# A change to a kernel

A Trainium2 kernel in raw Bass. Each change is traced through the code before it is run; then its result is given, and at the end why.

## The inputs

From the reference program:

~~~python
kernel_name = 'mk_adj_seq_d1_adj_r2_b36a2c'
~~~

The reference program's inputs, by name, type and shape:

~~~text
x: float32 [64, 128, 256]
adj: bool [64, 128, 128]
L0_gnn_ln1_g: float32 [256]
L0_gnn_ln1_b: float32 [256]
L0_gnn_ln2_g: float32 [256]
L0_gnn_ln2_b: float32 [256]
L0_gnn_Wq: float32 [256, 256]
L0_gnn_bq: float32 [256]
L0_gnn_Wk: float32 [256, 256]
L0_gnn_bk: float32 [256]
L0_gnn_Wv: float32 [256, 256]
L0_gnn_bv: float32 [256]
L0_gnn_Wo: float32 [256, 256]
L0_gnn_bo: float32 [256]
L0_gnn_W1: float32 [256, 1024]
L0_gnn_b1: float32 [1024]
L0_gnn_W2: float32 [1024, 256]
L0_gnn_b2: float32 [256]
~~~

## The kernel

This version passes the check below.

~~~python
from contextlib import ExitStack
import concourse.bass as bass
from concourse import mybir
F32 = mybir.dt.float32
F32R = mybir.dt.float32r
I32 = mybir.dt.int32
U8 = mybir.dt.uint8
ALU = mybir.AluOpType
ACT = mybir.ActivationFunctionType
P = 128
G = 4
HEADS = 8
EPS = 1e-5
MASKED = 1e30
RSQRT_GUESS = 1597463007.0
NEWTON = 3
RS_PARTS = 1 + NEWTON
RS_STEPS = 5 + 3 * NEWTON
BANK_COLS = 512
TA, TB, WA, WB = 4, 5, 6, 7
XT = 2
UP_BANKS = (WA, WB, TA, TB)
def wait(eng, sem, value):
    if isinstance(value, int) and value <= 0:
        return
    eng.wait_ge(sem, value)
def hold_for(eng, sem, value, passed):
    if isinstance(value, int):
        return wait(eng, sem, value)
    eng.wait_ge(sem, value)
    eng.sem_inc(passed, 1)
def graph_layer(nc, x, adj, ln1_g, ln1_b, ln2_g, ln2_b, Wq, bq, Wk, bk, Wv, bv, Wo, bo, W1, b1, W2, b2, out):
    B, S, H = x.shape
    FF = W1.shape[1]
    NG = B // G
    D = H // HEADS
    KC = H // P
    FC = FF // P
    R = P // D
    TOK = G * P
    SCALE = float(D) ** -0.5
    assert S == P and D == 32 and TOK == BANK_COLS and KC == 2
    with ExitStack() as ctx:
        def sb(name, shape, dt=F32):
            return ctx.enter_context(nc.sbuf_tensor(name, shape, dt))
        def sem(name):
            return ctx.enter_context(nc.semaphore(name))
        ps = ctx.enter_context(nc.psum_tensor("ps", [P, 8, BANK_COLS], F32))
        w_hi = sb("w_hi", [P, 4, KC, H], F32R)
        w_lo = sb("w_lo", [P, 4, KC, H], F32R)
        w1_hi = sb("w1_hi", [P, KC, FF], F32R)
        w1_lo = sb("w1_lo", [P, KC, FF], F32R)
        w2_hi = sb("w2_hi", [P, FC, H], F32R)
        w2_lo = sb("w2_lo", [P, FC, H], F32R)
        stage_a = sb("stage_a", [P, 4, KC, H])
        stage_b = sb("stage_b", [P, KC, FF])
        stage_c = sb("stage_c", [P, FC, H])
        g1c, b1c, g2c, b2c = (sb(n, [P, KC]) for n in ("g1c", "b1c", "g2c", "b2c"))
        bqkv = sb("bqkv", [P, 3, KC])
        bff = sb("bff", [P, FC])
        qkv_bias = sb("qkv_bias", [P, 3, KC])
        ff_bias = sb("ff_bias", [P, FC])
        v_bias_wide = sb("v_bias_wide", [P, KC, P])
        bo_row = sb("bo_row", [P, H])
        b2_row = sb("b2_row", [P, H])
        o_bias_row = sb("o_bias_row", [P, H])
        ident = sb("ident", [P, P])
        x_in = sb("x_in", [P, G, H])
        adj_in = sb("adj_in", [P, G, S], U8)
        mask = sb("mask", [P, G, S])
        x_res = sb("x_res", [P, G, H])
        x_hat = sb("x_hat", [P, G, H])
        xT_hi = sb("xT_hi", [P, KC, TOK], F32R)
        xT_lo = sb("xT_lo", [P, KC, TOK], F32R)
        qT = sb("qT", [P, KC, TOK])
        kT = sb("kT", [P, KC, TOK])
        v_sb = sb("v_sb", [P, G, H])
        masked = sb("masked", [P, 2, HEADS, S])
        row_max = sb("row_max", [P, 2, HEADS])
        neg_max = sb("neg_max", [P, 2, HEADS])
        prob = sb("prob", [P, 2, HEADS, S])
        row_sum = sb("row_sum", [P, 2, HEADS])
        inv_sum = sb("inv_sum", [P, 2, HEADS])
        prob_n = sb("prob_n", [P, 2, HEADS, S])
        pT = sb("pT", [P, HEADS, S])
        oT_hi = sb("oT_hi", [P, KC, P], F32R)
        oT_lo = sb("oT_lo", [P, KC, P], F32R)
        x2 = sb("x2", [P, G, H])
        x2_res = sb("x2_res", [P, G, H])
        x2_hat = sb("x2_hat", [P, G, H])
        x2T_hi = sb("x2T_hi", [P, KC, TOK], F32R)
        x2T_lo = sb("x2T_lo", [P, KC, TOK], F32R)
        h_f32 = sb("h_f32", [P, 2, TOK])
        h_hi = sb("h_hi", [P, FC, TOK], F32R)
        h_lo = sb("h_lo", [P, FC, TOK], F32R)
        y_out = sb("y_out", [P, G, H])
        st = [sb(f"st{n}", [P, G, 6]) for n in (1, 2)]
        mv = [sb(f"mv{n}", [P, G, 2]) for n in (1, 2)]
        neg_mu = [sb(f"neg_mu{n}", [P, G]) for n in (1, 2)]
        rstd = [sb(f"rstd{n}", [P, G]) for n in (1, 2)]
        rs_tmp = [[sb(f"rs_{t}{n}", [P, G]) for t in ("var_eps", "neg_half", "a")] for n in (1, 2)]
        half_bits = sb("half_bits", [P, G], I32)
        wa_in, wb_in, wc_in, vec_in = (sem(n) for n in ("wa_in", "wb_in", "wc_in", "vec_in"))
        x_loaded, adj_loaded, y_stored = (sem(n) for n in ("x_loaded", "adj_loaded", "y_stored"))
        ident_ready, bias_mm, bias_ready, wide_ready, orow_mm, orow_ready, w_ready, fold = (
            sem(n) for n in ("ident_ready", "bias_mm", "bias_ready", "wide_ready", "orow_mm", "orow_ready",
                             "w_ready", "fold"))
        pe_xT, pe_qk, pe_v, pe_score, pe_pT, pe_pv, pe_wo, pe_x2T, pe_w1, pe_w2 = (
            sem(n) for n in ("pe_xT", "pe_qk", "pe_v", "pe_score", "pe_pT", "pe_pv", "pe_wo", "pe_x2T",
                             "pe_w1", "pe_w2"))
        xT_hi_ok, qk_ok, exp_ok, x2T_hi_ok, h_f32_ok, h_hi_ok, pT_a_ok, oT_hi_ok = (
            sem(n) for n in ("xT_hi_ok", "qk_ok", "exp_ok", "x2T_hi_ok", "h_f32_ok", "h_hi_ok", "pT_a_ok",
                             "oT_hi_ok"))
        xT_lo_ok, v_ok, max_ok, neg_max_ok, inv_ok, x2T_lo_ok, h_lo_ok, pT_b_ok, oT_lo_ok, x2_ok, y_ok = (
            sem(n) for n in ("xT_lo_ok", "v_ok", "max_ok", "neg_max_ok", "inv_ok", "x2T_lo_ok", "h_lo_ok",
                             "pT_b_ok", "oT_lo_ok", "x2_ok", "y_ok"))
        stats_ok = [sem(f"stats{n}_ok") for n in (1, 2)]
        mv_ok = [sem(f"mv{n}_ok") for n in (1, 2)]
        rs_step = [sem(f"rs_step{n}") for n in (1, 2)]
        prob_n_ok, x_hat_ok, x_res_ok, x2_res_ok, x2_hat_ok, mask_ok = (
            sem(n) for n in ("prob_n_ok", "x_hat_ok", "x_res_ok", "x2_res_ok", "x2_hat_ok", "mask_ok"))
        pool_passed, dve_passed = sem("pool_passed"), sem("dve_passed")
        block = ctx.enter_context(nc.Block())
        @block.sync
        def _(sp):
            def load_group(i, first_graph):
                wait(sp, x_hat_ok, i * G)
                wait(sp, x_res_ok, i * G)
                wait(sp, mask_ok, i)
                sp.dma_start(x_in[:, :, :], x[bass.ds(first_graph, G)].rearrange("g p d -> p g d")).then_inc(x_loaded, 16)
                sp.dma_start(adj_in[:, :, :], adj[bass.ds(first_graph, G)].rearrange("g p d -> p g d")).then_inc(adj_loaded, 16)
            def store_group(m, first_graph):
                for j in range(G):
                    wait(sp, y_ok, 1 + m * G + (j + 1))
                    sp.dma_start(out[bass.ds(first_graph + j, 1)].rearrange("g p d -> p (g d)"),
                                 y_out[:, j, :]).then_inc(y_stored, 16)
            sp.sem_inc(y_stored, 1)
            sp.sem_inc(y_ok, 1)
            for n, w in enumerate((Wq, Wk, Wv, Wo)):
                sp.dma_start(stage_a[:, n, :, :], w.rearrange("(c p) n -> p c n", p=P)).then_inc(wa_in, 16)
            load_group(0, 0)
            sp.dma_start(stage_b[:, :, :], W1.rearrange("(c p) n -> p c n", p=P)).then_inc(wb_in, 16)
            sp.dma_start(stage_c[:, :, :], W2.rearrange("(c p) n -> p c n", p=P)).then_inc(wc_in, 16)
            load_group(1, G)
            with sp.Fori(1, NG - 1) as i:
                ahead = sp.snap(i * G + G)
                behind = [sp.snap(i * G - G + j) for j in range(G)]
                load_group(i + 1, ahead)
                for j in range(G):
                    sp.wait_ge(y_ok, 1 + i * G - G + (j + 1))
                    sp.dma_start(out[bass.ds(behind[j], 1)].rearrange("g p d -> p (g d)"),
                                 y_out[:, j, :]).then_inc(y_stored, 16)
            store_group(NG - 2, (NG - 2) * G)
            store_group(NG - 1, (NG - 1) * G)
            sp.wait_ge(y_stored, 1 + 16 * B)
        @block.tensor
        def _(pe):
            def split_mm(dst, pairs, before_lo=lambda: None):
                passes = [p for sh, sl, mh, ml in pairs for p in ((sh, mh), (sl, mh))]
                passes += [(sh, ml) for sh, sl, mh, ml in pairs]
                for n, (s, m) in enumerate(passes):
                    if n == 2 * len(pairs):
                        before_lo()
                    last = pe.matmul(dst, s, m, start=(n == 0), stop=(n == len(passes) - 1))
                return last
            def transpose_group(src, bank, done):
                for c in range(KC):
                    for j in range(G):
                        last = pe.transpose(ps[:, bank + c, j * P:(j + 1) * P], src[:, j, c * P:(c + 1) * P], ident[:, :])
                    last.then_inc(done, 1)
            def transpose_x(i):
                wait(pe, x_hat_ok, i * G + G)
                transpose_group(x_hat, XT, pe_xT)
            def q_k(i, products):
                for b in products:
                    n, c = divmod(b, KC)
                    cols = slice(c * P, (c + 1) * P)
                    if b == 0:
                        wait(pe, xT_hi_ok, i * KC + KC)
                        wait(pe, max_ok, i * G * KC)
                    split_mm(ps[:, b, :],
                             [(w_hi[:, n, k, cols], w_lo[:, n, k, cols], xT_hi[:, k, :], xT_lo[:, k, :])
                              for k in range(KC)], lambda: wait(pe, xT_lo_ok, i * KC + KC)).then_inc(pe_qk, 1)
            def values(i, graphs):
                for j in graphs:
                    if j == 0:
                        wait(pe, x2_ok, i * G)
                    if j == 1:
                        wait(pe, y_ok, 1 + i * G - G)
                    rows = slice(j * P, (j + 1) * P)
                    split_mm(ps[:, (WA, WB, TA, TB)[j], 0:H],
                             [(xT_hi[:, k, rows], xT_lo[:, k, rows], w_hi[:, 2, k, :], w_lo[:, 2, k, :])
                              for k in range(KC)]).then_inc(pe_v, 1)
            def scores(i, j):
                if j == 0:
                    wait(pe, qk_ok, i * 4 + 4)
                else:
                    wait(pe, max_ok, i * G * KC + j * KC)
                rows = slice(j * P, (j + 1) * P)
                for c in range(KC):
                    for r in range(R):
                        part = slice(r * D, (r + 1) * D)
                        last = pe.matmul(ps[:, r, c * P:(c + 1) * P], qT[part, c, rows], kT[part, c, rows],
                                         start=True, stop=True)
                last.then_inc(pe_score, 1)
            def transpose_probs(i, j):
                if j == 0:
                    wait(pe, v_ok, i * G + G)
                    wait(pe, h_hi_ok, i * FC)
                else:
                    wait(pe, oT_hi_ok, i * G + j)
                    wait(pe, oT_lo_ok, i * G + j)
                for c in range(KC):
                    wait(pe, prob_n_ok, i * G * KC + (j * KC + c + 1))
                    for r in range(R):
                        last = pe.transpose(ps[:, TA + c, r * P:(r + 1) * P], prob_n[:, j % 2, c * R + r, :], ident[:, :])
                    last.then_inc(pe_pT, 1)
            def attend(i, j):
                wait(pe, pT_a_ok, i * G + (j + 1))
                wait(pe, pT_b_ok, i * G + (j + 1))
                for c in range(KC):
                    for r in range(R):
                        h = c * R + r
                        last = pe.matmul(ps[r * D:(r + 1) * D, TA, c * P:(c + 1) * P], v_sb[:, j, h * D:(h + 1) * D],
                                         pT[:, h, :], start=True, stop=True)
                last.then_inc(pe_pv, 1)
            def project(i, j):
                wait(pe, oT_hi_ok, i * G + (j + 1))
                wait(pe, oT_lo_ok, i * G + (j + 1))
                wait(pe, x2_ok, i * G + j)
                split_mm(ps[:, WA, 0:H], [(oT_hi[:, k, :], oT_lo[:, k, :], w_hi[:, 3, k, :], w_lo[:, 3, k, :])
                                          for k in range(KC)]).then_inc(pe_wo, 1)
            def mlp_transpose(m, v_read):
                wait(pe, v_ok, v_read)
                wait(pe, x2_hat_ok, m * G + G)
                transpose_group(x2_hat, TA, pe_x2T)
            def mlp_up(m):
                wait(pe, x2T_hi_ok, m * KC + KC)
                for f in range(FC):
                    cols = slice(f * P, (f + 1) * P)
                    if f >= 4:
                        wait(pe, h_hi_ok, m * FC + (f - 3))
                    split_mm(ps[:, UP_BANKS[f % 4], :],
                             [(w1_hi[:, k, cols], w1_lo[:, k, cols], x2T_hi[:, k, :], x2T_lo[:, k, :])
                              for k in range(KC)], lambda: wait(pe, x2T_lo_ok, m * KC + KC)).then_inc(pe_w1, 1)
            def mlp_down(m, j, half=None):
                rows = slice(j * P, (j + 1) * P)
                passes = [p for f in range(FC) for p in ((h_hi[:, f, rows], w2_hi[:, f, :]),
                                                         (h_hi[:, f, rows], w2_lo[:, f, :]),
                                                         (h_lo[:, f, rows], w2_hi[:, f, :]))]
                first, end = {None: (0, 3 * FC), 0: (0, 3 * FC // 2), 1: (3 * FC // 2, 3 * FC)}[half]
                if first == 0:
                    wait(pe, h_hi_ok, m * FC + FC)
                    wait(pe, h_lo_ok, m * FC + FC)
                    wait(pe, y_ok, 1 + m * G + j)
                for n in range(first, end):
                    last = pe.matmul(ps[:, WB, 0:H], *passes[n], start=(n == 0), stop=(n == 3 * FC - 1))
                if end == 3 * FC:
                    last.then_inc(pe_w2, 1)
            def body(i, with_mlp, with_next):
                m = i - 1
                q_k(i, (0,))
                if with_mlp:
                    project(m, G - 1)
                q_k(i, (1, 2, 3))
                values(i, (0, 1))
                scores(i, 0)
                values(i, (2, 3))
                if with_mlp:
                    mlp_transpose(m, i * G + G)
                scores(i, 1)
                if with_mlp:
                    mlp_up(m)
                for j in range(G):
                    last = j == G - 1
                    if with_mlp and last:
                        mlp_down(m, j, 0)
                    transpose_probs(i, j)
                    if j >= 1:
                        project(i, j - 1)
                    if with_next and last:
                        transpose_x(i + 1)
                    if with_mlp:
                        mlp_down(m, j, 1 if last else None)
                    attend(i, j)
                    if j + 2 < G:
                        scores(i, j + 2)
            pe.wait_ge(wa_in, 64)
            pe.wait_ge(vec_in, 16 * 10)
            for n in range(3):
                for c in range(KC):
                    for k in range(KC):
                        pe.matmul(ps[:, 0, n * KC + c:n * KC + c + 1], stage_a[:, n, k, c * P:(c + 1) * P],
                                  b1c[:, k:k + 1], start=(k == 0), stop=(k == KC - 1))
            pe.wait_ge(wb_in, 16)
            for f in range(FC):
                for k in range(KC):
                    last = pe.matmul(ps[:, 0, 8 + f:9 + f], stage_b[:, k, f * P:(f + 1) * P], b2c[:, k:k + 1],
                                     start=(k == 0), stop=(k == KC - 1))
            last.then_inc(bias_mm, 1)
            pe.wait_ge(wide_ready, 1)
            for k in range(KC):
                last = pe.matmul(ps[:, 1, 0:H], v_bias_wide[:, k, :], stage_a[:, 3, k, :], start=(k == 0), stop=(k == KC - 1))
            last.then_inc(orow_mm, 1)
            pe.wait_ge(ident_ready, 2)
            pe.wait_ge(orow_ready, 1)
            pe.wait_ge(w_ready, 7)
            transpose_x(0)
            body(0, False, True)
            pe.wait_ge(w_ready, 11)
            with pe.Fori(1, NG - 1) as i:
                body(i, True, True)
            body(NG - 1, True, False)
            project(NG - 1, G - 1)
            mlp_transpose(NG - 1, NG * G)
            pe.wait_ge(x2_ok, NG * G)
            pe.wait_ge(y_ok, 1 + (NG - 1) * G)
            mlp_up(NG - 1)
            for j in range(G):
                mlp_down(NG - 1, j)
        @block.scalar
        def _(act):
            def copy_T(i, hi, bank, mm_done, done):
                for c in range(KC):
                    wait(act, mm_done, i * KC + (c + 1))
                    act.copy(hi[:, c, :], ps[:, bank + c, :]).then_inc(done, 1)
            def q_k(i):
                for n, dst in enumerate((qT, kT)):
                    for c in range(KC):
                        wait(act, pe_qk, i * 4 + (n * KC + c + 1))
                        act.activation(dst[:, c, :], ps[:, n * KC + c, :], ACT.Identity, bias=qkv_bias[:, n, c:c + 1],
                                       scale=(SCALE, 1.0)[n]).then_inc(qk_ok, 1)
            def exps(i, j, chunks=range(KC)):
                for c in chunks:
                    wait(act, neg_max_ok, i * G * KC + (j * KC + c + 1))
                    for h in range(c * R, (c + 1) * R):
                        last = act.activation(prob[:, j % 2, h, :], masked[:, j % 2, h, :], ACT.Exp,
                                              bias=neg_max[:, j % 2, h:h + 1], accum_out=row_sum[:, j % 2, h:h + 1])
                    last.then_inc(exp_ok, 1)
            def probs_T(i, j):
                wait(act, pe_pT, i * G * KC + (j * KC + 1))
                act.copy(pT[:, 0:R, :], ps[:, TA, :].rearrange("p (h q) -> p h q", h=R)).then_inc(pT_a_ok, 1)
            def attn_hi(i, j):
                wait(act, pe_pv, i * G + (j + 1))
                act.copy(oT_hi[:, :, :], ps[:, TA, 0:KC * P].rearrange("p (c q) -> p c q", c=KC)).then_inc(oT_hi_ok, 1)
            def gelus(m):
                for f in range(FC):
                    wait(act, pe_w1, m * FC + (f + 1))
                    if f >= 2:
                        wait(act, h_lo_ok, m * FC + (f - 1))
                    act.activation(h_f32[:, f % 2, :], ps[:, UP_BANKS[f % 4], :], ACT.Gelu,
                                   bias=ff_bias[:, f:f + 1]).then_inc(h_f32_ok, 1)
                    act.activation(h_hi[:, f, :], ps[:, UP_BANKS[f % 4], :], ACT.Gelu,
                                   bias=ff_bias[:, f:f + 1]).then_inc(h_hi_ok, 1)
            def body(i, with_mlp, with_next):
                q_k(i)
                exps(i, 0, (0,))
                if with_mlp:
                    copy_T(i - 1, x2T_hi, TA, pe_x2T, x2T_hi_ok)
                exps(i, 0, (1,))
                if with_mlp:
                    gelus(i - 1)
                for j in range(G):
                    probs_T(i, j)
                    if j + 1 < G:
                        exps(i, j + 1)
                    elif with_next:
                        copy_T(i + 1, xT_hi, XT, pe_xT, xT_hi_ok)
                    attn_hi(i, j)
            for t, src in ((g1c[:, :], ln1_g), (b1c[:, :], ln1_b), (g2c[:, :], ln2_g), (b2c[:, :], ln2_b), (bqkv[:, 0, :], bq),
                           (bqkv[:, 1, :], bk), (bqkv[:, 2, :], bv), (bff[:, :], b1)):
                act.dma_start(t, src.rearrange("(c p) -> p c", p=P), allow_slow_non_contiguous=True).then_inc(vec_in, 16)
            act.dma_start(bo_row[:, :], bo.partition_broadcast(P)).then_inc(vec_in, 16)
            act.dma_start(b2_row[:, :], b2.partition_broadcast(P)).then_inc(vec_in, 16)
            act.wait_ge(bias_ready, 3)
            copy_T(0, xT_hi, XT, pe_xT, xT_hi_ok)
            body(0, False, True)
            with act.Fori(1, NG - 1) as i:
                body(i, True, True)
            body(NG - 1, True, False)
            copy_T(NG - 1, x2T_hi, TA, pe_x2T, x2T_hi_ok)
            gelus(NG - 1)
        @block.vector
        def _(dve):
            def stats(ln, i, j, src):
                dve.bn_stats(st[ln][:, j, :], src[:, j, :]).then_inc(stats_ok[ln], 1)
                hold_for(dve, stats_ok[ln], i * G + (j + 1), dve_passed)
                dve.bn_aggr(mv[ln][:, j, :], st[ln][:, j, :]).then_inc(mv_ok[ln], 1)
            def rsqrt_var(ln, i, part):
                step = [0 if part == 0 else 5 + 3 * (part - 1)]
                def link(ins):
                    step[0] += 1
                    ins.then_inc(rs_step[ln], 1)
                    wait(dve, rs_step[ln], i * RS_STEPS + step[0])
                y, (ve, nh, a) = rstd[ln], rs_tmp[ln]
                if part == 0:
                    wait(dve, mv_ok[ln], i * G + G)
                    dve.tensor_scalar(neg_mu[ln][:, :], mv[ln][:, :, 0], -1.0, None, ALU.mult).then_inc(rs_step[ln], 1)
                    step[0] += 1
                    link(dve.tensor_scalar(ve[:, :], mv[ln][:, :, 1], EPS, None, ALU.add))
                    link(dve.tensor_scalar(half_bits[:, :], ve[:, :].bitcast(I32), 1, None, ALU.logical_shift_right))
                    link(dve.tensor_scalar(y[:, :].bitcast(I32), half_bits[:, :], -1.0, RSQRT_GUESS, ALU.mult, ALU.add))
                    link(dve.tensor_scalar(nh[:, :], ve[:, :], -0.5, None, ALU.mult))
                else:
                    link(dve.tensor_tensor(a[:, :], y[:, :], y[:, :], ALU.mult))
                    link(dve.tensor_tensor(a[:, :], a[:, :], nh[:, :], ALU.mult))
                    link(dve.scalar_tensor_tensor(out=y[:, :], in0=a[:, :], scalar=1.5, in1=y[:, :],
                                                  op0=ALU.add, op1=ALU.mult))
            def lo_T(i, lo, hi, bank, hi_ok, done):
                for c in range(KC):
                    wait(dve, hi_ok, i * KC + (c + 1))
                    dve.tensor_tensor(lo[:, c, :], ps[:, bank + c, :], hi[:, c, :], ALU.subtract).then_inc(done, 1)
            def values(i, graphs):
                for j in graphs:
                    wait(dve, pe_v, i * G + (j + 1))
                    dve.tensor_copy(v_sb[:, j, :], ps[:, (WA, WB, TA, TB)[j], 0:H]).then_inc(v_ok, 1)
            def maxima(i, j):
                if j == 0:
                    wait(dve, mask_ok, i + 1)
                hold_for(dve, pe_score, i * G + (j + 1), dve_passed)
                for c in range(KC):
                    for r in range(R):
                        h = c * R + r
                        last = dve.tensor_tensor_reduce(masked[:, j % 2, h, :], ps[:, r, c * P:(c + 1) * P], mask[:, j, :],
                                                        1.0, -3.0e38, ALU.add, ALU.max, row_max[:, j % 2, h:h + 1])
                    last.then_inc(max_ok, 1)
                    wait(dve, max_ok, i * G * KC + (j * KC + c + 1))
                    dve.tensor_scalar(neg_max[:, j % 2, c * R:(c + 1) * R], row_max[:, j % 2, c * R:(c + 1) * R], -1.0, None,
                                      ALU.mult).then_inc(neg_max_ok, 1)
            def inverse(i, j, c):
                wait(dve, exp_ok, i * G * KC + (j * KC + c + 1))
                hs = slice(c * R, (c + 1) * R)
                dve.reciprocal(inv_sum[:, j % 2, hs], row_sum[:, j % 2, hs]).then_inc(inv_ok, 1)
            def probs_T(i, j):
                wait(dve, pe_pT, i * G * KC + (j * KC + KC))
                dve.tensor_copy(pT[:, R:2 * R, :], ps[:, TB, :].rearrange("p (h q) -> p h q", h=R)).then_inc(pT_b_ok, 1)
            def attn_lo(i, j):
                wait(dve, oT_hi_ok, i * G + (j + 1))
                dve.tensor_tensor(oT_lo[:, :, :], ps[:, TA, 0:KC * P].rearrange("p (c q) -> p c q", c=KC),
                                  oT_hi[:, :, :], ALU.subtract).then_inc(oT_lo_ok, 1)
            def residual(i, j):
                wait(dve, pe_wo, i * G + (j + 1))
                if j == 0:
                    wait(dve, x_res_ok, i * G + G)
                    wait(dve, x2_hat_ok, i * G)
                    wait(dve, x2_res_ok, i * G)
                dve.tensor_tensor(x2[:, j, :], ps[:, WA, 0:H], x_res[:, j, :], ALU.add).then_inc(x2_ok, 1)
                wait(dve, x2_ok, i * G + (j + 1))
                stats(1, i, j, x2)
            def gelu_lo(m, meanwhile=lambda f: None):
                for f in range(FC):
                    wait(dve, h_hi_ok, m * FC + (f + 1))
                    dve.tensor_tensor(h_lo[:, f, :], h_f32[:, f % 2, :], h_hi[:, f, :], ALU.subtract).then_inc(h_lo_ok, 1)
                    meanwhile(f)
            def finish(m, j):
                wait(dve, pe_w2, m * G + (j + 1))
                wait(dve, x2_res_ok, m * G + (j + 1))
                wait(dve, y_stored, 1 + m * G * 16)
                dve.tensor_tensor(y_out[:, j, :], ps[:, WB, 0:H], x2_res[:, j, :], ALU.add).then_inc(y_ok, 1)
            def ln1_stats(i, j):
                if j == 0:
                    wait(dve, x_loaded, (i + 1) * 16)
                    wait(dve, x_hat_ok, i * G)
                stats(0, i, j, x_in)
            def next_ln1(i, f):
                if f < G:
                    ln1_stats(i + 1, f)
                else:
                    rsqrt_var(0, i + 1, f - G)
            def body(i, with_mlp, with_next):
                m = i - 1
                if with_mlp:
                    residual(m, G - 1)
                    for part in range(RS_PARTS):
                        rsqrt_var(1, m, part)
                values(i, (0, 1))
                maxima(i, 0)
                values(i, (2, 3))
                if with_mlp:
                    lo_T(m, x2T_lo, x2T_hi, TA, x2T_hi_ok, x2T_lo_ok)
                maxima(i, 1)
                for c in range(KC):
                    inverse(i, 0, c)
                meanwhile = (lambda f: next_ln1(i, f)) if with_next else (lambda f: None)
                if with_mlp:
                    gelu_lo(m, meanwhile)
                else:
                    for f in range(FC):
                        meanwhile(f)
                for j in range(G):
                    last = j == G - 1
                    probs_T(i, j)
                    if j >= 1:
                        residual(i, j - 1)
                    if last:
                        if with_next:
                            lo_T(i + 1, xT_lo, xT_hi, XT, xT_hi_ok, xT_lo_ok)
                        attn_lo(i, j)
                        if with_mlp:
                            finish(m, j)
                    else:
                        inverse(i, j + 1, 0)
                        if with_mlp:
                            finish(m, j)
                        inverse(i, j + 1, 1)
                        attn_lo(i, j)
                    if j + 2 < G:
                        maxima(i, j + 2)
            for j in range(G):
                ln1_stats(0, j)
            for part in range(RS_PARTS):
                rsqrt_var(0, 0, part)
            dve.wait_ge(wa_in, 64)
            dve.wait_ge(vec_in, 16 * 10)
            for n in range(3):
                for k in range(KC):
                    dve.tensor_scalar(w_hi[:, n, k, :], stage_a[:, n, k, :], g1c[:, k:k + 1], None, ALU.mult).then_inc(fold, 1)
            dve.tensor_copy(w_hi[:, 3, :, :], stage_a[:, 3, :, :]).then_inc(fold, 1)
            dve.wait_ge(fold, 7)
            for n in range(3):
                for k in range(KC):
                    dve.scalar_tensor_tensor(out=w_lo[:, n, k, :], in0=stage_a[:, n, k, :], scalar=g1c[:, k:k + 1],
                                             in1=w_hi[:, n, k, :], op0=ALU.mult, op1=ALU.subtract).then_inc(w_ready, 1)
            dve.tensor_tensor(w_lo[:, 3, :, :], stage_a[:, 3, :, :], w_hi[:, 3, :, :], ALU.subtract).then_inc(w_ready, 1)
            dve.wait_ge(bias_mm, 1)
            dve.tensor_tensor(qkv_bias[:, :, :], ps[:, 0, 0:3 * KC].rearrange("p (n c) -> p n c", n=3), bqkv[:, :, :],
                              ALU.add).then_inc(bias_ready, 1)
            dve.tensor_tensor(ff_bias[:, :], ps[:, 0, 8:8 + FC], bff[:, :], ALU.add).then_inc(bias_ready, 1)
            dve.wait_ge(bias_ready, 2)
            dve.tensor_scalar(qkv_bias[:, 0, :], qkv_bias[:, 0, :], SCALE, None, ALU.mult).then_inc(bias_ready, 1)
            dve.tensor_copy(v_bias_wide[:, :, :], qkv_bias[:, 2, :].unsqueeze(2).broadcast_to([P, KC, P])).then_inc(wide_ready, 1)
            dve.wait_ge(orow_mm, 1)
            dve.tensor_tensor(o_bias_row[:, :], ps[:, 1, 0:H], bo_row[:, :], ALU.add).then_inc(orow_ready, 1)
            dve.wait_ge(wb_in, 16)
            for k in range(KC):
                dve.tensor_scalar(w1_hi[:, k, :], stage_b[:, k, :], g2c[:, k:k + 1], None, ALU.mult).then_inc(fold, 1)
            dve.wait_ge(wc_in, 16)
            for k in range(2):
                half = slice(k * FC // 2, (k + 1) * FC // 2)
                dve.tensor_copy(w2_hi[:, half, :], stage_c[:, half, :]).then_inc(fold, 1)
            dve.wait_ge(fold, 11)
            for k in range(KC):
                dve.scalar_tensor_tensor(out=w1_lo[:, k, :], in0=stage_b[:, k, :], scalar=g2c[:, k:k + 1],
                                         in1=w1_hi[:, k, :], op0=ALU.mult, op1=ALU.subtract).then_inc(w_ready, 1)
            for k in range(2):
                half = slice(k * FC // 2, (k + 1) * FC // 2)
                dve.tensor_tensor(w2_lo[:, half, :], stage_c[:, half, :], w2_hi[:, half, :], ALU.subtract).then_inc(w_ready, 1)
            lo_T(0, xT_lo, xT_hi, XT, xT_hi_ok, xT_lo_ok)
            body(0, False, True)
            with dve.Fori(1, NG - 1) as i:
                body(i, True, True)
            body(NG - 1, True, False)
            residual(NG - 1, G - 1)
            for part in range(RS_PARTS):
                rsqrt_var(1, NG - 1, part)
            lo_T(NG - 1, x2T_lo, x2T_hi, TA, x2T_hi_ok, x2T_lo_ok)
            gelu_lo(NG - 1)
            for j in range(G):
                finish(NG - 1, j)
        @block.gpsimd
        def _(pool):
            def hold(sem, value):
                hold_for(pool, sem, value, pool_passed)
            def make_mask(i):
                hold(adj_loaded, (i + 1) * 16)
                hold(max_ok, i * G * KC)
                nc.gpsimd.tensor_scalar(mask[:, :, :], adj_in[:, :, :], MASKED, -MASKED, ALU.mult, ALU.add).then_inc(mask_ok, 1)
            def apply_ln(ln, i, dst, src, done):
                hold(rs_step[ln], (i + 1) * RS_STEPS)
                for j in range(G):
                    nc.gpsimd.tensor_scalar(dst[:, j, :], src[:, j, :], neg_mu[ln][:, j:j + 1], rstd[ln][:, j:j + 1],
                                            ALU.add, ALU.mult).then_inc(done, 1)
            def ln1(i):
                hold(pe_xT, i * KC)
                apply_ln(0, i, x_hat, x_in, x_hat_ok)
            def add_o_bias(i, j):
                wait(pool, x2_ok, i * G + (j - G + 1))
                nc.gpsimd.tensor_tensor(x_res[:, j, :], x_in[:, j, :], o_bias_row[:, :], ALU.add).then_inc(x_res_ok, 1)
            def normalise(i, j):
                for c in range(KC):
                    wait(pool, inv_ok, i * G * KC + (j * KC + c + 1))
                    hs = slice(c * R, (c + 1) * R)
                    nc.gpsimd.tensor_tensor(prob_n[:, j % 2, hs, :], prob[:, j % 2, hs, :],
                                            inv_sum[:, j % 2, hs].unsqueeze(2).broadcast_to([P, R, S]), ALU.mult).then_inc(prob_n_ok, 1)
            def add_b2(i, j):
                wait(pool, x2_ok, i * G + (j + 1))
                wait(pool, y_ok, 1 + i * G + (j - G + 1))
                nc.gpsimd.tensor_tensor(x2_res[:, j, :], x2[:, j, :], b2_row[:, :], ALU.add).then_inc(x2_res_ok, 1)
            def body(i, with_next):
                normalise(i, 0)
                normalise(i, 1)
                if with_next:
                    ln1(i + 1)
                normalise(i, 2)
                add_b2(i, 0)
                if with_next:
                    add_o_bias(i + 1, 0)
                normalise(i, 3)
                if with_next:
                    make_mask(i + 1)
                for j in range(1, G):
                    add_b2(i, j)
                    if with_next:
                        add_o_bias(i + 1, j)
                hold(pe_x2T, i * KC)
                apply_ln(1, i, x2_hat, x2, x2_hat_ok)
            nc.gpsimd.memset(ident[:, :], 0.0).then_inc(ident_ready, 1)
            pool.wait_ge(ident_ready, 1)
            nc.gpsimd.affine_select(out=ident[:, :], in_=ident[:, :], compare_op=ALU.not_equal, fill=1.0, base=0,
                                    pattern=[[-1, P]], channel_multiplier=1).then_inc(ident_ready, 1)
            ln1(0)
            make_mask(0)
            pool.wait_ge(orow_ready, 1)
            for j in range(G):
                add_o_bias(0, j)
            body(0, True)
            with pool.Fori(1, NG - 1) as i:
                body(i, True)
            body(NG - 1, False)
_INS = ["x", "adj"] + ["L0_gnn_" + n for n in ("ln1_g", "ln1_b", "ln2_g", "ln2_b", "Wq", "bq", "Wk", "bk", "Wv", "bv",
                                               "Wo", "bo", "W1", "b1", "W2", "b2")]
def kernel(**inputs):
    import numpy as _np
    import concourse.bacc as _bacc
    from concourse import mybir as _mybir
    from concourse.bass_utils import run_bass_kernel_spmd as _run
    nc = _bacc.Bacc("TRN2", target_bir_lowering=False, num_devices=1)
    arrays, args = {}, []
    for name in _INS:
        a = _np.ascontiguousarray(inputs[name])
        arrays[f"in_{name}"] = a
        args.append(nc.dram_tensor(f"in_{name}", a.shape, _mybir.dt.from_np(a.dtype), kind="ExternalInput").ap())
    out = nc.dram_tensor("out_0", arrays["in_x"].shape, _mybir.dt.float32, kind="ExternalOutput").ap()
    graph_layer(nc, *args, out)
    r = _run(nc, [arrays], core_ids=[0])
    return r.results[0]["out_0"]
~~~

## The check

Each version is built for the chip and then run in the instruction-level simulator with its race detector on. The run must end, and the outputs must be finite and agree with the reference within bounds. A version can fail by a data race, a semaphore race, a deadlock, NaN or inf, wrong values, a read of memory that it has not written, or a refusal by the build. The simulator fills memory that was never written with NaN and refuses most reads of bytes that still belong to an earlier tile. The race detector takes semaphore waits and drains, with what follows from them, as order. Queue order serves between TensorE's matmuls and transposes, except in the row-tile case below; on another engine it does not order a compute instruction's write after an earlier compute instruction's read, whatever the distance. It also counts as data races, when nothing orders them, two engines on one PSUM bank and 32-partition quadrant, reads included; two matmuls from different row tiles of one tiling mode into one bank and quadrant; and two Pool instructions in which different Q7 cores both read or both write the same 16 partitions, the cores being counted from each operand's start partition. A wait on an engine's compute instruction covers its earlier compute instructions. Most reads of SBUF or PSUM bytes last written under another tensor's name are refused, padding included.

## Change 1, to the kernel above

~~~diff
--- before.py
+++ after.py
@@ -19,7 +19,7 @@
 BANK_COLS = 512
 TA, TB, WA, WB = 4, 5, 6, 7
 XT = 2
-UP_BANKS = (WA, WB, TA, TB)
+UP_BANKS = (WA, WB, TA, TB, 0, 1, 2, 3)
 def wait(eng, sem, value):
     if isinstance(value, int) and value <= 0:
         return
@@ -105,6 +105,7 @@
         ident_ready, bias_mm, bias_ready, wide_ready, orow_mm, orow_ready, w_ready, fold = (
             sem(n) for n in ("ident_ready", "bias_mm", "bias_ready", "wide_ready", "orow_mm", "orow_ready",
                              "w_ready", "fold"))
+        ff_bias_ready = sem("ff_bias_ready")
         pe_xT, pe_qk, pe_v, pe_score, pe_pT, pe_pv, pe_wo, pe_x2T, pe_w1, pe_w2 = (
             sem(n) for n in ("pe_xT", "pe_qk", "pe_v", "pe_score", "pe_pT", "pe_pv", "pe_wo", "pe_x2T",
                              "pe_w1", "pe_w2"))
@@ -114,11 +115,12 @@
         xT_lo_ok, v_ok, max_ok, neg_max_ok, inv_ok, x2T_lo_ok, h_lo_ok, pT_b_ok, oT_lo_ok, x2_ok, y_ok = (
             sem(n) for n in ("xT_lo_ok", "v_ok", "max_ok", "neg_max_ok", "inv_ok", "x2T_lo_ok", "h_lo_ok",
                              "pT_b_ok", "oT_lo_ok", "x2_ok", "y_ok"))
+        x2_hat_b_ok = sem("x2_hat_b_ok")
         stats_ok = [sem(f"stats{n}_ok") for n in (1, 2)]
         mv_ok = [sem(f"mv{n}_ok") for n in (1, 2)]
         rs_step = [sem(f"rs_step{n}") for n in (1, 2)]
-        prob_n_ok, x_hat_ok, x_res_ok, x2_res_ok, x2_hat_ok, mask_ok = (
-            sem(n) for n in ("prob_n_ok", "x_hat_ok", "x_res_ok", "x2_res_ok", "x2_hat_ok", "mask_ok"))
+        prob_n_ok, x_hat_ok, x_res_ok, x2_res_ok, x2_hat_a_ok, mask_ok = (
+            sem(n) for n in ("prob_n_ok", "x_hat_ok", "x_res_ok", "x2_res_ok", "x2_hat_a_ok", "mask_ok"))
         pool_passed, dve_passed = sem("pool_passed"), sem("dve_passed")
         block = ctx.enter_context(nc.Block())
         @block.sync
@@ -136,9 +138,9 @@
                                  y_out[:, j, :]).then_inc(y_stored, 16)
             sp.sem_inc(y_stored, 1)
             sp.sem_inc(y_ok, 1)
+            load_group(0, 0)
             for n, w in enumerate((Wq, Wk, Wv, Wo)):
                 sp.dma_start(stage_a[:, n, :, :], w.rearrange("(c p) n -> p c n", p=P)).then_inc(wa_in, 16)
-            load_group(0, 0)
             sp.dma_start(stage_b[:, :, :], W1.rearrange("(c p) n -> p c n", p=P)).then_inc(wb_in, 16)
             sp.dma_start(stage_c[:, :, :], W2.rearrange("(c p) n -> p c n", p=P)).then_inc(wc_in, 16)
             load_group(1, G)
@@ -196,6 +198,8 @@
                     wait(pe, qk_ok, i * 4 + 4)
                 else:
                     wait(pe, max_ok, i * G * KC + j * KC)
+                    if j == 2:
+                        wait(pe, h_hi_ok, i * FC)
                 rows = slice(j * P, (j + 1) * P)
                 for c in range(KC):
                     for r in range(R):
@@ -206,7 +210,7 @@
             def transpose_probs(i, j):
                 if j == 0:
                     wait(pe, v_ok, i * G + G)
-                    wait(pe, h_hi_ok, i * FC)
+                    wait(pe, h_hi_ok, i * FC - 4)
                 else:
                     wait(pe, oT_hi_ok, i * G + j)
                     wait(pe, oT_lo_ok, i * G + j)
@@ -232,15 +236,16 @@
                                           for k in range(KC)]).then_inc(pe_wo, 1)
             def mlp_transpose(m, v_read):
                 wait(pe, v_ok, v_read)
-                wait(pe, x2_hat_ok, m * G + G)
+                wait(pe, x2_hat_a_ok, m * 2 + 2)
+                wait(pe, x2_hat_b_ok, m * 2 + 2)
                 transpose_group(x2_hat, TA, pe_x2T)
-            def mlp_up(m):
+            def mlp_up(m, scores_read):
                 wait(pe, x2T_hi_ok, m * KC + KC)
                 for f in range(FC):
                     cols = slice(f * P, (f + 1) * P)
-                    if f >= 4:
-                        wait(pe, h_hi_ok, m * FC + (f - 3))
-                    split_mm(ps[:, UP_BANKS[f % 4], :],
+                    if f == 4:
+                        wait(pe, max_ok, scores_read)
+                    split_mm(ps[:, UP_BANKS[f], :],
                              [(w1_hi[:, k, cols], w1_lo[:, k, cols], x2T_hi[:, k, :], x2T_lo[:, k, :])
                               for k in range(KC)], lambda: wait(pe, x2T_lo_ok, m * KC + KC)).then_inc(pe_w1, 1)
             def mlp_down(m, j, half=None):
@@ -250,10 +255,14 @@
                                                          (h_lo[:, f, rows], w2_hi[:, f, :]))]
                 first, end = {None: (0, 3 * FC), 0: (0, 3 * FC // 2), 1: (3 * FC // 2, 3 * FC)}[half]
                 if first == 0:
-                    wait(pe, h_hi_ok, m * FC + FC)
-                    wait(pe, h_lo_ok, m * FC + FC)
                     wait(pe, y_ok, 1 + m * G + j)
+                    if j == 0:
+                        wait(pe, h_hi_ok, m * FC + 2)
                 for n in range(first, end):
+                    if j == 0 and n % 3 == 0 and n > 3:
+                        wait(pe, h_hi_ok, m * FC + (n // 3 + 1))
+                    if j == 0 and n % 3 == 2:
+                        wait(pe, h_lo_ok, m * FC + (n // 3 + 1))
                     last = pe.matmul(ps[:, WB, 0:H], *passes[n], start=(n == 0), stop=(n == 3 * FC - 1))
                 if end == 3 * FC:
                     last.then_inc(pe_w2, 1)
@@ -270,7 +279,7 @@
                     mlp_transpose(m, i * G + G)
                 scores(i, 1)
                 if with_mlp:
-                    mlp_up(m)
+                    mlp_up(m, i * G * KC + 2 * KC)
                 for j in range(G):
                     last = j == G - 1
                     if with_mlp and last:
@@ -285,29 +294,30 @@
                     attend(i, j)
                     if j + 2 < G:
                         scores(i, j + 2)
+            pe.wait_ge(ident_ready, 2)
+            transpose_x(0)
             pe.wait_ge(wa_in, 64)
             pe.wait_ge(vec_in, 16 * 10)
             for n in range(3):
                 for c in range(KC):
                     for k in range(KC):
-                        pe.matmul(ps[:, 0, n * KC + c:n * KC + c + 1], stage_a[:, n, k, c * P:(c + 1) * P],
-                                  b1c[:, k:k + 1], start=(k == 0), stop=(k == KC - 1))
-            pe.wait_ge(wb_in, 16)
-            for f in range(FC):
-                for k in range(KC):
-                    last = pe.matmul(ps[:, 0, 8 + f:9 + f], stage_b[:, k, f * P:(f + 1) * P], b2c[:, k:k + 1],
-                                     start=(k == 0), stop=(k == KC - 1))
+                        last = pe.matmul(ps[:, TA, n * KC + c:n * KC + c + 1], stage_a[:, n, k, c * P:(c + 1) * P],
+                                         b1c[:, k:k + 1], start=(k == 0), stop=(k == KC - 1))
             last.then_inc(bias_mm, 1)
             pe.wait_ge(wide_ready, 1)
             for k in range(KC):
-                last = pe.matmul(ps[:, 1, 0:H], v_bias_wide[:, k, :], stage_a[:, 3, k, :], start=(k == 0), stop=(k == KC - 1))
+                last = pe.matmul(ps[:, TB, 0:H], v_bias_wide[:, k, :], stage_a[:, 3, k, :], start=(k == 0), stop=(k == KC - 1))
             last.then_inc(orow_mm, 1)
-            pe.wait_ge(ident_ready, 2)
+            pe.wait_ge(w_ready, 7)
             pe.wait_ge(orow_ready, 1)
-            pe.wait_ge(w_ready, 7)
-            transpose_x(0)
             body(0, False, True)
             pe.wait_ge(w_ready, 11)
+            for f in range(FC):
+                for k in range(KC):
+                    last = pe.matmul(ps[:, WB, f:f + 1], stage_b[:, k, f * P:(f + 1) * P], b2c[:, k:k + 1],
+                                     start=(k == 0), stop=(k == KC - 1))
+            last.then_inc(bias_mm, 1)
+            pe.wait_ge(ff_bias_ready, 1)
             with pe.Fori(1, NG - 1) as i:
                 body(i, True, True)
             body(NG - 1, True, False)
@@ -315,7 +325,7 @@
             mlp_transpose(NG - 1, NG * G)
             pe.wait_ge(x2_ok, NG * G)
             pe.wait_ge(y_ok, 1 + (NG - 1) * G)
-            mlp_up(NG - 1)
+            mlp_up(NG - 1, NG * G * KC)
             for j in range(G):
                 mlp_down(NG - 1, j)
         @block.scalar
@@ -348,9 +358,9 @@
                     wait(act, pe_w1, m * FC + (f + 1))
                     if f >= 2:
                         wait(act, h_lo_ok, m * FC + (f - 1))
-                    act.activation(h_f32[:, f % 2, :], ps[:, UP_BANKS[f % 4], :], ACT.Gelu,
+                    act.activation(h_f32[:, f % 2, :], ps[:, UP_BANKS[f], :], ACT.Gelu,
                                    bias=ff_bias[:, f:f + 1]).then_inc(h_f32_ok, 1)
-                    act.activation(h_hi[:, f, :], ps[:, UP_BANKS[f % 4], :], ACT.Gelu,
+                    act.activation(h_hi[:, f, :], ps[:, UP_BANKS[f], :], ACT.Gelu,
                                    bias=ff_bias[:, f:f + 1]).then_inc(h_hi_ok, 1)
             def body(i, with_mlp, with_next):
                 q_k(i)
@@ -372,9 +382,10 @@
                 act.dma_start(t, src.rearrange("(c p) -> p c", p=P), allow_slow_non_contiguous=True).then_inc(vec_in, 16)
             act.dma_start(bo_row[:, :], bo.partition_broadcast(P)).then_inc(vec_in, 16)
             act.dma_start(b2_row[:, :], b2.partition_broadcast(P)).then_inc(vec_in, 16)
-            act.wait_ge(bias_ready, 3)
             copy_T(0, xT_hi, XT, pe_xT, xT_hi_ok)
+            act.wait_ge(bias_ready, 2)
             body(0, False, True)
+            act.wait_ge(ff_bias_ready, 1)
             with act.Fori(1, NG - 1) as i:
                 body(i, True, True)
             body(NG - 1, True, False)
@@ -442,11 +453,16 @@
                 wait(dve, pe_wo, i * G + (j + 1))
                 if j == 0:
                     wait(dve, x_res_ok, i * G + G)
-                    wait(dve, x2_hat_ok, i * G)
+                    wait(dve, x2_hat_a_ok, i * 2)
                     wait(dve, x2_res_ok, i * G)
                 dve.tensor_tensor(x2[:, j, :], ps[:, WA, 0:H], x_res[:, j, :], ALU.add).then_inc(x2_ok, 1)
                 wait(dve, x2_ok, i * G + (j + 1))
                 stats(1, i, j, x2)
+            def x2_hat_b(i):
+                wait(dve, pe_x2T, i * KC)
+                for j in (2, 3):
+                    dve.tensor_scalar(x2_hat[:, j, :], x2[:, j, :], neg_mu[1][:, j:j + 1], rstd[1][:, j:j + 1],
+                                      ALU.add, ALU.mult).then_inc(x2_hat_b_ok, 1)
             def gelu_lo(m, meanwhile=lambda f: None):
                 for f in range(FC):
                     wait(dve, h_hi_ok, m * FC + (f + 1))
@@ -463,16 +479,31 @@
                     wait(dve, x_hat_ok, i * G)
                 stats(0, i, j, x_in)
             def next_ln1(i, f):
-                if f < G:
-                    ln1_stats(i + 1, f)
-                else:
-                    rsqrt_var(0, i + 1, f - G)
+                if f < RS_PARTS:
+                    rsqrt_var(0, i + 1, f)
+            def split_mlp_weights():
+                dve.wait_ge(wb_in, 16)
+                for k in range(KC):
+                    dve.tensor_scalar(w1_hi[:, k, :], stage_b[:, k, :], g2c[:, k:k + 1], None, ALU.mult).then_inc(fold, 1)
+                dve.wait_ge(wc_in, 16)
+                for k in range(2):
+                    half = slice(k * FC // 2, (k + 1) * FC // 2)
+                    dve.tensor_copy(w2_hi[:, half, :], stage_c[:, half, :]).then_inc(fold, 1)
+                dve.wait_ge(fold, 11)
+                for k in range(KC):
+                    dve.scalar_tensor_tensor(out=w1_lo[:, k, :], in0=stage_b[:, k, :], scalar=g2c[:, k:k + 1],
+                                             in1=w1_hi[:, k, :], op0=ALU.mult, op1=ALU.subtract).then_inc(w_ready, 1)
+                for k in range(2):
+                    half = slice(k * FC // 2, (k + 1) * FC // 2)
+                    dve.tensor_tensor(w2_lo[:, half, :], stage_c[:, half, :], w2_hi[:, half, :],
+                                      ALU.subtract).then_inc(w_ready, 1)
             def body(i, with_mlp, with_next):
                 m = i - 1
                 if with_mlp:
                     residual(m, G - 1)
                     for part in range(RS_PARTS):
                         rsqrt_var(1, m, part)
+                    x2_hat_b(m)
                 values(i, (0, 1))
                 maxima(i, 0)
                 values(i, (2, 3))
@@ -481,12 +512,16 @@
                 maxima(i, 1)
                 for c in range(KC):
                     inverse(i, 0, c)
+                if with_next:
+                    for j in range(G):
+                        ln1_stats(i + 1, j)
                 meanwhile = (lambda f: next_ln1(i, f)) if with_next else (lambda f: None)
                 if with_mlp:
                     gelu_lo(m, meanwhile)
                 else:
                     for f in range(FC):
                         meanwhile(f)
+                    split_mlp_weights()
                 for j in range(G):
                     last = j == G - 1
                     probs_T(i, j)
@@ -522,37 +557,25 @@
                     dve.scalar_tensor_tensor(out=w_lo[:, n, k, :], in0=stage_a[:, n, k, :], scalar=g1c[:, k:k + 1],
                                              in1=w_hi[:, n, k, :], op0=ALU.mult, op1=ALU.subtract).then_inc(w_ready, 1)
             dve.tensor_tensor(w_lo[:, 3, :, :], stage_a[:, 3, :, :], w_hi[:, 3, :, :], ALU.subtract).then_inc(w_ready, 1)
+            lo_T(0, xT_lo, xT_hi, XT, xT_hi_ok, xT_lo_ok)
             dve.wait_ge(bias_mm, 1)
-            dve.tensor_tensor(qkv_bias[:, :, :], ps[:, 0, 0:3 * KC].rearrange("p (n c) -> p n c", n=3), bqkv[:, :, :],
+            dve.tensor_tensor(qkv_bias[:, :, :], ps[:, TA, 0:3 * KC].rearrange("p (n c) -> p n c", n=3), bqkv[:, :, :],
                               ALU.add).then_inc(bias_ready, 1)
-            dve.tensor_tensor(ff_bias[:, :], ps[:, 0, 8:8 + FC], bff[:, :], ALU.add).then_inc(bias_ready, 1)
-            dve.wait_ge(bias_ready, 2)
+            dve.wait_ge(bias_ready, 1)
+            dve.tensor_copy(v_bias_wide[:, :, :], qkv_bias[:, 2, :].unsqueeze(2).broadcast_to([P, KC, P])).then_inc(wide_ready, 1)
             dve.tensor_scalar(qkv_bias[:, 0, :], qkv_bias[:, 0, :], SCALE, None, ALU.mult).then_inc(bias_ready, 1)
-            dve.tensor_copy(v_bias_wide[:, :, :], qkv_bias[:, 2, :].unsqueeze(2).broadcast_to([P, KC, P])).then_inc(wide_ready, 1)
             dve.wait_ge(orow_mm, 1)
-            dve.tensor_tensor(o_bias_row[:, :], ps[:, 1, 0:H], bo_row[:, :], ALU.add).then_inc(orow_ready, 1)
-            dve.wait_ge(wb_in, 16)
-            for k in range(KC):
-                dve.tensor_scalar(w1_hi[:, k, :], stage_b[:, k, :], g2c[:, k:k + 1], None, ALU.mult).then_inc(fold, 1)
-            dve.wait_ge(wc_in, 16)
-            for k in range(2):
-                half = slice(k * FC // 2, (k + 1) * FC // 2)
-                dve.tensor_copy(w2_hi[:, half, :], stage_c[:, half, :]).then_inc(fold, 1)
-            dve.wait_ge(fold, 11)
-            for k in range(KC):
-                dve.scalar_tensor_tensor(out=w1_lo[:, k, :], in0=stage_b[:, k, :], scalar=g2c[:, k:k + 1],
-                                         in1=w1_hi[:, k, :], op0=ALU.mult, op1=ALU.subtract).then_inc(w_ready, 1)
-            for k in range(2):
-                half = slice(k * FC // 2, (k + 1) * FC // 2)
-                dve.tensor_tensor(w2_lo[:, half, :], stage_c[:, half, :], w2_hi[:, half, :], ALU.subtract).then_inc(w_ready, 1)
-            lo_T(0, xT_lo, xT_hi, XT, xT_hi_ok, xT_lo_ok)
+            dve.tensor_tensor(o_bias_row[:, :], ps[:, TB, 0:H], bo_row[:, :], ALU.add).then_inc(orow_ready, 1)
             body(0, False, True)
+            dve.wait_ge(bias_mm, 2)
+            dve.tensor_tensor(ff_bias[:, :], ps[:, WB, 0:FC], bff[:, :], ALU.add).then_inc(ff_bias_ready, 1)
             with dve.Fori(1, NG - 1) as i:
                 body(i, True, True)
             body(NG - 1, True, False)
             residual(NG - 1, G - 1)
             for part in range(RS_PARTS):
                 rsqrt_var(1, NG - 1, part)
+            x2_hat_b(NG - 1)
             lo_T(NG - 1, x2T_lo, x2T_hi, TA, x2T_hi_ok, x2T_lo_ok)
             gelu_lo(NG - 1)
             for j in range(G):
@@ -565,14 +588,14 @@
                 hold(adj_loaded, (i + 1) * 16)
                 hold(max_ok, i * G * KC)
                 nc.gpsimd.tensor_scalar(mask[:, :, :], adj_in[:, :, :], MASKED, -MASKED, ALU.mult, ALU.add).then_inc(mask_ok, 1)
-            def apply_ln(ln, i, dst, src, done):
+            def apply_ln(ln, i, dst, src, graphs, done):
                 hold(rs_step[ln], (i + 1) * RS_STEPS)
-                for j in range(G):
+                for j in graphs:
                     nc.gpsimd.tensor_scalar(dst[:, j, :], src[:, j, :], neg_mu[ln][:, j:j + 1], rstd[ln][:, j:j + 1],
                                             ALU.add, ALU.mult).then_inc(done, 1)
             def ln1(i):
                 hold(pe_xT, i * KC)
-                apply_ln(0, i, x_hat, x_in, x_hat_ok)
+                apply_ln(0, i, x_hat, x_in, range(G), x_hat_ok)
             def add_o_bias(i, j):
                 wait(pool, x2_ok, i * G + (j - G + 1))
                 nc.gpsimd.tensor_tensor(x_res[:, j, :], x_in[:, j, :], o_bias_row[:, :], ALU.add).then_inc(x_res_ok, 1)
@@ -603,7 +626,7 @@
                     if with_next:
                         add_o_bias(i + 1, j)
                 hold(pe_x2T, i * KC)
-                apply_ln(1, i, x2_hat, x2, x2_hat_ok)
+                apply_ln(1, i, x2_hat, x2, (0, 1), x2_hat_a_ok)
             nc.gpsimd.memset(ident[:, :], 0.0).then_inc(ident_ready, 1)
             pool.wait_ge(ident_ready, 1)
             nc.gpsimd.affine_select(out=ident[:, :], in_=ident[:, :], compare_op=ALU.not_equal, fill=1.0, base=0,
~~~

### Trace

1. Hunks in order:
- `UP_BANKS` grows to eight: WA, WB, TA, TB (6, 7, 4, 5), then banks 0..3.
- New semaphores `ff_bias_ready` and `x2_hat_b_ok`; `x2_hat_ok` becomes `x2_hat_a_ok`.
- SP: `load_group(0, 0)` precedes the weight DMAs.
- PE: `scores` j == 2 gains `h_hi_ok`; `transpose_probs` j == 0 waits `i * FC - 4`; `mlp_transpose` waits on both halves; `mlp_up` drops the per-f waits and gains `max_ok` at f == 4; `mlp_down` waits per f at j == 0.
- PE prologue: `transpose_x(0)` first, bias matmuls in TA and TB, ff bias in WB after body 0.
- ACT: full `UP_BANKS` index, `bias_ready` 2, `ff_bias_ready`.
- DVE: `x2_hat_b`, stats before `gelu_lo`, `split_mlp_weights` inside body 0, `lo_T(0)` earlier, ff bias after body 0.
- Pool: `apply_ln` takes `graphs`; LN2 covers (0, 1) only.

2. Banks 0..3 in `mlp_up`. The constant `i * FC - 4` and the eight-entry tuple fit FC = 8; `next_ln1` with f up to 7 in the old code also fits eight. At i = 1, scores(1,0) and scores(1,1) fill banks 0..3, and f == 4 waits `max_ok` >= 8 + 4 = 12. Each `maxima` adds KC = 2, so 12 means graphs 0 and 1 are read. scores(1,1) is issued before `mlp_up`, and DVE runs `maxima(i, 1)` before `gelu_lo`, so no cycle forms. Does scores(1,2) overwrite a bank that Gelu still reads? It waits `h_hi_ok` >= 8, which is gelus(0) complete, and the `h_f32` activation precedes the `h_hi` one on ACT. Closed.

3. Banks 4..7. f = 0 writes WA after `v_ok` i*G+G. f = 2 writes TA after `x2T_hi_ok`, and after `x2T_lo_ok`, which was waited inside f = 0. `transpose_probs(i, 0)` writes TA and TB after `h_hi_ok` >= i*8 - 4 = m*8 + 4, which covers f = 2 and 3. At i = 0 the value is -4, an integer, and is skipped; at i = 1 it is 4. `project(i, 0)` writes WA after that. `mlp_down` writes WB after `h_hi_ok` m*8 + 2, which covers f = 1. Closed.

4. Are the operands of `mlp_down` j = 0 ready? n = 0..4 use h_hi 0 and 1, covered by +2. n = 6 waits 3, n = 21 waits 8. n = 2 waits h_lo 1, n = 23 waits h_lo 8. Later j follow in PE order with all eight done. The next Gelu writes `h_f32[:, 0]` after `pe_w1`, issued after this h_lo = 8 wait, so the buffer reuse is ordered. For progress, ACT runs every Gelu before `probs_T`, and DVE runs `gelu_lo` with work that needs no later PE result. The waits in the middle of the sum close.

5. Last trip and tail. Body NG-1 waits `max_ok` (NG-1)*8 + 4. The tail passes NG*8, which is every maximum. WA has `x2_ok` NG*G and WB has `y_ok` 1+(NG-1)*G before `mlp_up`. `transpose_x(i+1)` writes banks 2 and 3 after scores(i,3) has been consumed: `transpose_probs(i,3)` waits its `prob_n_ok`. Nothing open.

6. Prologue. PE needs ident 2 and `x_hat_ok` 4. DVE supplies the statistics after `x_loaded` 16, and Pool runs ln1(0). ACT copies banks 2 and 3 without waiting on a bias. DVE then runs `lo_T(0)`, which needs only `xT_hi_ok`, before `bias_mm` 1. PE's bias matmuls need only wa_in and vec_in. Chain: bias_mm 1 → bias_ready 1 → wide_ready → orow_mm → orow_ready → body 0. No cycle.
The last DVE read of TA precedes `wide_ready`, and that of TB carries `orow_ready`; PE waits for both before values(0, (2, 3)) rewrites those banks. `bias_ready` now totals 2, which ACT waits for before its scaled bias. The `v_bias_wide` copy reads part 2 while the scaling writes part 0, so they are disjoint.

7. Weights. PE lost `wait_ge(wb_in, 16)`. Who orders its read of `stage_b`? DVE waits wb_in before w1_hi, and `w_ready` 11 follows; PE waits `w_ready` 11 before the ff matmuls. `fold` 7 + 4 = 11 and `w_ready` 7 + 4 = 11 agree. wc_in is issued before `load_group(1, G)` and needs nothing. The body 0 DVE wait `x_loaded` 32 needs x_hat 4, x_res 4 and mask 1, all from Pool's prologue.

8. ff bias in WB. The last use is values(0, 1), read by DVE, with `v_ok` 4 waited by PE. `bias_mm` reaches 2 and DVE reads WB with `ff_bias_ready`; PE and ACT both wait for it before the loop. Both `bias_mm` increments come from PE in order, so each value has one meaning. `bff` is covered by DVE's vec_in wait.

9. `x2_hat_b(m)` on DVE. It reads x2[:, 2:4], neg_mu[1] and rstd[1]; `x2_ok` and the last `rs_step` were waited. It writes x2_hat[:, 2:4] after `pe_x2T` m*2, the transposes of m-1. Does DVE later overwrite x2[:, 2] or rstd[1] with only queue order? `maxima(i, 0)` waits on its own later `max_ok`, which covers the earlier instructions. Pool's reads of x2[:, 0:2] are covered by `x2_hat_a_ok` i*2 in residual j = 0, and its `add_b2` reads by `x2_res_ok`. PE waits for m*2+2 on both semaphores, two increments each. The operands are SBUF [P, G] columns as pointer scalars, legal on VectorE as the Trainium skill's VectorE page states, and of one dtype.

10. The first loop trip of that wait is `pe_x2T` >= 0, where `y_ok` and `y_stored` carry an offset of 1 that keeps their loop waits at 1 or more. The semaphore is really 0 there: PE increments it only after `x2_hat_b_ok` 2, so no increment can meet the wait early and the hardware condition holds. A plain `wait` rather than `hold_for` also precedes a pointer-scalar instruction. The Trainium skill does not say that either form is refused, so this is a residual risk and not a finding.

11. Stats hoisting. `ln1_stats(i+1, j)` waits x_loaded (i+2)*16. SP's load of i+1 needs x_hat, x_res and mask of group i, made in body i-1, and SP's prior stores need `y_ok` of group i-2, made in body i-1. None depends on `gelu_lo(m)`. `rsqrt_var(0, ...)` then uses f 0..3 and waits `mv_ok`. `half_bits` is shared by both norms, but every link is waited.

12. Forecast: no fault found. The riskiest new access is the `mlp_up` write of banks 0..3 between two score rounds, closed by `wait(pe, max_ok, scores_read)` before it and `wait(pe, h_hi_ok, i * FC)` at scores j == 2 after it. The remaining doubt is the loop wait with value 0 in `x2_hat_b`. A pass is expected.

Verdict before the run: it passes the check (chance of passing: 73 in 100).

### Result

The version passed the check.

## Why change 1 passed

A near version failed with a data race:

~~~text
PsumBankConflict: PSUM bank conflict (core 0): PE WRITE(ps) and the earlier Activation READ(ps) both use PSUM bank 7, partitions 0-31, and nothing orders them: the earlier instruction is Activation instruction #1022 and engine PE is only synchronized with Activation instructions through #1020.
Prior Instruction I-1862 : ACT Activation out=[dt.float32r@h_hi_set+512:[[4096, 128], [1, 512]]] in=[dt.float32@ps_set+3584:[[4096, 128], [1, 512]], dt.float32@ff_bias_set+1:[[8, 128], [1, 1]], 1, 0] func=ActivationFunctionType.Gelu  update:S[h_hi_ok]++1
[cut]
~~~

From that version to this one:

~~~diff
--- before.py
+++ after.py
@@ -257,6 +257,8 @@
                 if first == 0:
                     wait(pe, y_ok, 1 + m * G + j)
+                    if j == 0:
+                        wait(pe, h_hi_ok, m * FC + 2)
                 for n in range(first, end):
-                    if j == 0 and n % 3 == 0:
+                    if j == 0 and n % 3 == 0 and n > 3:
                         wait(pe, h_hi_ok, m * FC + (n // 3 + 1))
                     if j == 0 and n % 3 == 2:
~~~

The place most easily broken is PSUM bank 7, WB. `UP_BANKS[1]` is WB, so the f = 1 Gelus read it, and `mlp_down` writes it from its first matmul. Inside `body` the new `wait(pe, h_hi_ok, i * FC - 4)` in `transpose_probs(i, 0)`, equal to m * 8 + 4, comes before `mlp_down(m, 0)` and already covers f = 1. The tail has no `transpose_probs`: `mlp_up(NG - 1, ...)` is followed at once by `mlp_down(NG - 1, j)`. There `wait(pe, h_hi_ok, m * FC + 2)` keeps it right. The value 2 covers the second Gelu of f = 1, and ACT's earlier instructions with it.

The near version waited for only m * FC + 1 at n = 0 and reached 2 at n = 3. The message fits. The ACT instruction writes `h_hi_set+512` (f = 1) and reads `ps_set+3584`, which is 7 * 512. PE is synchronized through #1020, likely the `h_hi` Gelu of f = 0, while #1022 is still unordered. That the pair is in the tail is likely, since the code covers the loop. The rule, two engines on one bank and quadrant, comes from the message, and the Trainium skill's PSUM page states the same for the chip. The operand data was ready in both versions; only the bank was not.

The trace in hindsight. The forecast was right. Step 3 decided it, with "`mlp_down` writes WB after `h_hi_ok` m*8 + 2, which covers f = 1". It did not note that this line is needed only in the tail, where `transpose_probs` is absent; step 5 covered the tail's bank waits before `mlp_up` but not this one. Step 12 named banks 0..3 as the riskiest access, while the near run broke on bank 7. The result settles, for the simulator and build, step 10's doubt over the loop wait with value 0 in `x2_hat_b`; a chip is not run.

To carry over. When a wait for all of a buffer's producers is split into waits per operand, check separately that the first matmul's output bank has been read out by the other engine, and check the tail, where waits that the loop body supplies are missing.
